# A change to a kernel

A Trainium2 kernel in raw Bass. Each change is traced through the code before it is run; then its result is given, and at the end why.

## The inputs

From the reference program:

~~~python
kernel_name = 'mk_lm_tower_d2_tok_ids1024_r4_42d23b'
~~~

The reference program's inputs, by name, type and shape:

~~~text
x: int32 [8, 512]
L0_tok_U: float32 [25000, 64]
L0_tok_s: float32 [64]
L0_tok_Vt: float32 [64, 256]
L0_attn_W_qkv: float32 [768, 256]
L0_attn_b_qkv: float32 [768]
L0_attn_W_out: float32 [256, 256]
L0_attn_b_out: float32 [256]
L0_ffn_router_w: float32 [256, 8]
L0_ffn_router_b: float32 [8]
L0_ffn_sw1: float32 [256, 512]
L0_ffn_sb1: float32 [512]
L0_ffn_sw2: float32 [512, 256]
L0_ffn_sb2: float32 [256]
L0_ffn_rw1: float32 [8, 256, 512]
L0_ffn_rb1: float32 [8, 512]
L0_ffn_rw2: float32 [8, 512, 256]
L0_ffn_rb2: float32 [8, 256]
L1_attn_qA: float32 [4, 4, 4]
L1_attn_qS: float32 [4, 64, 64]
L1_attn_qb: float32 [256]
L1_attn_kA: float32 [4, 4, 4]
L1_attn_kS: float32 [4, 64, 64]
L1_attn_kb: float32 [256]
L1_attn_vA: float32 [4, 4, 4]
L1_attn_vS: float32 [4, 64, 64]
L1_attn_vb: float32 [256]
L1_attn_oA: float32 [4, 4, 4]
L1_attn_oS: float32 [4, 64, 64]
L1_attn_ob: float32 [256]
L1_attn_g1: float32 [256]
L1_attn_b1: float32 [256]
L1_attn_g2: float32 [256]
L1_attn_b2: float32 [256]
L1_ffn_router_w: float32 [16, 256]
L1_ffn_router_b: float32 [16]
L1_ffn_w1: float32 [1024, 256]
L1_ffn_b1: float32 [1024]
L1_ffn_w2: float32 [256, 1024]
L1_ffn_b2: float32 [256]
~~~

## The kernel

This version passes the check below. Parts that the changes do not touch are left out, as marked.

~~~python
from contextlib import ExitStack
import numpy as np
import concourse.bass as bass
from concourse import mybir
ALU = mybir.AluOpType
ACT = mybir.ActivationFunctionType
AX = mybir.AxisListType
F32 = mybir.dt.float32
BF16 = mybir.dt.bfloat16
I32 = mybir.dt.int32
P = 128
BATCH, SEQ, D = 8, 512, 256
TOKENS = BATCH * SEQ
TILES = TOKENS // P
SEQ_TILES = SEQ // P
DC = D // P
RANK = 64
HEADS, HD = 16, 16
HALF = HEADS // 2
BH = BATCH * HEADS
KEEP = int(SEQ * 0.3)
QK_SCALE = D ** -0.5
PARTS_Q = (0, 0, 0, 1, 1, 1, 2, 2)
PARTS_K = (0, 1, 2, 0, 1, 2, 0, 1)
SLOTS = len(PARTS_Q)
BIG = 2.0 ** 100
WINDOW = 8
# ... lines 28 to 34 stand in the diff
         'v_kept', 'sd', 'ones'],
 'attend': ['half0_loaded', 'half1_loaded', 'scores', 'copied', 'count0', 'count1', 'count2', 'thr1', 'thr2', 'masked', 'pushed',
            'best8', 'replaced', 'over', 'picked', 'exps', 'probs', 'turned', 'moved', 'pv', 'normed', 'needs', 'over_read',
            'small', 'nmaxed'],
 'moe': ['small', 'logits', 'shifted', 'exped', 'weights', 'wT_made', 'wT_kept', 'bias_made', 'bias_added', 'w_loaded0',
         'w_loaded1', 'hidden', 'active', 'made', 'h_unused', 'y_free'],
 'cos': ['loaded', 'built', 'made', 'kept', 'scored', 'mixed', 'summed', 'norm', 'omade', 'oadded'],
 'ffn': ['small', 'w_loaded', 'logits', 'shifted', 'exped', 'mask', 'mT_made', 'mT_kept', 'hidden', 'spread', 'relu', 'masked',
         'made', 'added', 'stored', 'h_unused']}
class Steps:
    def __init__(self, engine, semaphore, base):
        self.engine, self.semaphore, self.base, self.number = engine, semaphore, base, {}
    def did(self, name, operation):
        operation.then_inc(self.semaphore, 1)
        self.number[name] = len(self.number) + 1
    def after(self, name):
        self.engine.wait_ge(self.semaphore, self.base + self.number[name])
    def end(self):
        return self.base + len(self.number)
def load_constants(nc, t, m, sems):
    loaded = sems("const_loaded")
    with nc.Block() as block:
        @block.sync
        def _(sp):
            pairs = [(m.ident[:], t["ident"]), (m.ids[:], t["ids"]), (m.s_col[:], t["s_col"]),
                     (m.vt[:], t["Vt"]), (m.qk_bias[:], t["qk_bias"]), (m.half_mask[:], t["half_mask"]),
                     (m.rank8[:], t["rank8"].to_broadcast((P, 8)))]
# ... lines 62 to 68 left out
        def _(v):
            nc.vector.memset(m.eps[:], LN_EPS)
            nc.vector.memset(m.ones[:], 1.0)
            v.wait_ge(loaded, 16 * 7)
            nc.vector.tensor_scalar(m.qk_bias[:, 0:DC], m.qk_bias[:, 0:DC], QK_SCALE, None, ALU.mult)
def embed(nc, t, m, sems):
    gathered = [sems(f"gathered{g}") for g in range(4)]
    turned, scaled, made, kept = sems("u_turned"), sems("u_scaled"), sems("rows_made"), sems("rows_kept")
    with ExitStack() as c:
        rows = c.enter_context(nc.sbuf_tensor("u_rows", [P, TILES, RANK], F32))
        uT = c.enter_context(nc.sbuf_tensor("uT", [RANK, 2, SEQ], F32))
# ... lines 80 to 83 left out
        def _(pool):
            for i in range(TILES):
                pool.indirect_dma_start(
                    out=rows[:, i, :], out_offset=None, in_=t["U"],
                    in_offset=bass.IndirectOffsetOnAxis(ap=m.ids[:, i:i + 1], axis=0),
                ).then_inc(gathered[i // 8], 16)
        @block.tensor
        def _(pe):
            for g in range(BATCH):
# ... lines 93 to 100 left out
                if g >= 2:
                    pe.wait_ge(kept, 2 * (g - 1))
# ... lines 103 to 114 left out
        def _(act):
            for i in range(0, TILES, 2):
                act.wait_ge(made, i + 2)
                nc.scalar.copy(m.resid[:, i:i + 2, :], psH[:, (i // 2) % 4, :].rearrange("p (n d) -> p n d", n=2)).then_inc(kept, 1)
def norm_stats(nc, v, st, src, mean, var, n=TILES):
# ... lines 120 to 122 left out
    even, odd = st[:, :, 1:2].rearrange("p n a -> p (n a)"), st[:, :, 4:5].rearrange("p n a -> p (n a)")
# ... lines 124 to 135 left out
def norm_turn(nc, m, sems, tag, src, keep, xT, gain=None, shift=None):
    vars_ready, root, rows_ready = sems("vars_ready" + tag), sems("root" + tag), sems("xhat_ready" + tag)
    turned, moved = sems("x_turned" + tag), sems("x_moved" + tag)
    G = 2
    STEPS = TILES // G
    WIDE = 8
    with ExitStack() as c:
        st = c.enter_context(nc.sbuf_tensor("ln_st" + tag, [P, TILES, 6], F32))
# ... lines 144 to 147 left out
        if keep is None:
            ring = c.enter_context(nc.sbuf_tensor("xhat" + tag, [P, 2 * G, D], F32))
        ps = c.enter_context(nc.psum_tensor("psN" + tag, [P, 2, 512], F32))
        block = c.enter_context(nc.Block())
        row = (lambda i: ring[:, i % (2 * G), :]) if keep is None else (lambda i: keep[:, i, :])
        @block.vector
        def _(v):
# ... lines 155 to 159 left out
            for i in range(TILES):
                step = i // G
                if keep is None and i % G == 0 and step >= 2:
                    v.wait_ge(turned, step - 1)
# ... lines 164 to 192 left out
def qkv(nc, t, m, sems):
# ... lines 194 to 196 left out
    with ExitStack() as c:
        sb = lambda n, sh, dt=F32: c.enter_context(nc.sbuf_tensor(n, sh, dt))
# ... lines 199 to 213 left out
        def _(sp):
            sp.dma_start(w[:], t["W_qkvT"].rearrange("(c p) e -> p c e", p=P)).then_inc(w_loaded, 16)
            sp.dma_start(vb[:], t["v_bias"].to_broadcast((P, D))).then_inc(w_loaded, 16)
# ... lines 217 to 224 left out
        def _(pe):
            pe.wait_ge(w_loaded, 32)
            for b in range(BATCH):
# ... lines 228 to 234 left out
                for i in range(SEQ_TILES):
                    for ch in range(DC):
                        mm = nc.tensor.matmul(psV[:, i // 2, (i % 2) * D:(i % 2 + 1) * D],
                                              m.xT[:, ch, bass.ds(b * SEQ + i * P, P)], w[:, ch, 2 * D:3 * D],
# ... lines 239 to 251 left out
        def _(act):
            with act.Fori(0, BATCH) as b:
# ... lines 254 to 266 left out
            nc.scalar.activation(m.step[:], m.step[:], ACT.Sqrt).then_inc(s["sd"], 1)
        @block.gpsimd
        def _(pool):
            with pool.Fori(0, BATCH) as b:
                for j in range(NCH):
                    pool.wait_ge(s["part2"], START + b * NCH + (j + 1))
                    nc.gpsimd.tensor_tensor(parts[:, j, 2, :], rest[:, j, :], parts[:, j, 1, :], ALU.subtract).then_inc(s["part3"], 1)
        @block.vector
        def _(v):
            nc.vector.memset(m.v_aug[:, :, :, HD:HD + 1], 1.0).then_inc(s["ones"], 1)
            v.wait_ge(w_loaded, 32)
            with v.Fori(0, BATCH) as b:
                v.wait_ge(s["stored"], START + 16 * NCH * b)
                v.wait_ge(s["guess"], START + b)
                for j in range(NCH):
# ... lines 282 to 286 left out
                    nc.vector.tensor_tensor(rest[:, j, :], qk[:, j, :], parts[:, j, 0, :], ALU.subtract).then_inc(s["rest1"], 1)
# ... lines 288 to 295 left out
                for i in range(SEQ_TILES):
                    v.wait_ge(s["v_made"], START + b * SEQ_TILES + (i // 2 * 2 + 2))
                    nc.vector.tensor_tensor(m.v_aug[:, bass.ds(b * HEADS, HEADS), i, 0:HD],
                                            psV[:, i // 2, (i % 2) * D:(i % 2 + 1) * D].rearrange("p (h d) -> p h d", h=HEADS),
                                            vb[:].rearrange("p (h d) -> p h d", h=HEADS), ALU.add).then_inc(s["v_kept"], 1)
                v.wait_ge(s["guess"], START + b + 1)
                for ch in range(DC):
                    nc.vector.tensor_copy(m.thr0[:, bass.ds(b * HEADS + ch * HALF, HALF), :],
                                          guess[:, :, ch, 0, :].rearrange("p i h -> p h i"))
                    op = nc.vector.tensor_copy(m.step[:, bass.ds(b * HEADS + ch * HALF, HALF), :],
                                               guess[:, :, ch, 1, :].rearrange("p i h -> p h i"))
                v.drain().then_inc(s["guess_kept"], 1)
# ... lines 308 to 314 stand in the diff
    HB = 2 * BATCH
    with ExitStack() as c:
        sb = lambda n, sh, dt=F32: c.enter_context(nc.sbuf_tensor(n, sh, dt))
        ring = [sb(n, [P, HEADS, SEQ], BF16) for n in ("q_ring", "k_ring")]
        X = sb("X", [P, 2, ST, SEQ])
        E = sb("E", [P, 2, ST, SEQ])
# ... lines 321 to 327 stand in the diff
        cnt = sb("cnt", [P, 3, ST])
        dist = sb("dist", [P, 4, ST])
        nthr = sb("nthr", [P, 4, ST])
        thr = sb("thr", [P, ST])
        top = sb("top", [P, ST])
        slope, wish, sq_d, gap, partner = (sb("upd_" + n, [P, ST]) for n in ("slope", "wish", "sq", "gap", "partner"))
        mv = sb("upd_moves", [P, 3, ST])
        flip = sb("upd_flips", [P, 3, ST], I32)
        c3 = sb("c3", [P, ST])
        need = sb("need", [P, ST])
# ... lines 338 to 344 stand in the diff
        psO = c.enter_context(nc.psum_tensor("psO_at", [P, 512], F32))
        O = psO[:, 0:ST * (HD + 1)].rearrange("p (i d) -> p i d", i=ST)
        over_ps = psO[0:1, 256:256 + 3 * ST]
        block = c.enter_context(nc.Block())
        @block.sync
        def _(sp):
            def load(hb_of, half):
                for which, parts in ((0, PARTS_Q), (1, PARTS_K)):
                    for slot in range(SLOTS):
                        src = m.parts_dram[which][bass.ds(hb_of, 1), parts[slot], half * P:(half + 1) * P, :]
                        sp.dma_start(ring[which][slot * HD:(slot + 1) * HD, half * HALF:(half + 1) * HALF, :],
                                     src.rearrange("o (h d) n -> d (o h) n", d=HD)).then_inc(s[f"half{half}_loaded"], 16)
            load(0, 0)
            load(0, 1)
            with sp.Fori(1, BATCH) as b:
# ... lines 360 to 363 left out
        def _(pe):
# ... lines 365 to 368 left out
            def scores(h, i):
                r = h % HEADS
                return nc.tensor.matmul(psS[:, i, :], ring[0][:, bass.ds(r, 1), i * P:(i + 1) * P].rearrange("p o n -> p (o n)"),
                                        ring[1][:, bass.ds(r, 1), :].rearrange("p o n -> p (o n)"), start=True, stop=True)
# ... lines 373 to 376 left out
            def push_selected(h):
                r = h % HEADS
                for i in range(ST):
                    pe.wait_ge(s["masked"], START + ST * h + (i + 1))
                    nc.tensor.matmul(psS[:, i, :], ring[0][:, bass.ds(r, 1), i * P:(i + 1) * P].rearrange("p o n -> p (o n)"),
                                     ring[1][:, bass.ds(r, 1), :].rearrange("p o n -> p (o n)"), start=True, stop=False)
                    nc.tensor.matmul(psS[:, i, :], push[:], M[:, i, :], start=False, stop=True).then_inc(s["pushed"], 1)
            def next_scores(h):
                ring_ready(h)
                for i in range(ST):
                    pe.wait_ge(s["replaced"], START + ST * (h - 2) + (i + 1))
                    scores(h, i).then_inc(s["scores"], 1)
            def count_over(h):
                pe.wait_ge(s["needs"], START + h + 1)
                if not (isinstance(h, int) and h < 2):
                    pe.wait_ge(s["normed"], START + h - 1)
                nc.tensor.matmul(over_ps, m.ones[:, 0:1], overs[:].rearrange("p a i -> p (a i)"),
                                 start=True, stop=True, skip_group_check=True).then_inc(s["over"], 1)
            def values(h):
                pe.wait_ge(s["moved"], START + ST * (h + 1))
                pe.wait_ge(s["over_read"], START + (BH if isinstance(h, int) and h >= BH - 2 else h + 2))
                if not (isinstance(h, int) and h == 0):
                    pe.wait_ge(s["normed"], START + h)
                for i in range(ST):
                    for j in range(ST):
                        mm = nc.tensor.matmul(O[:, i, :], PT[:, i, j * P:(j + 1) * P],
                                              m.v_aug[:, bass.ds(h, 1), j, :].rearrange("p o d -> p (o d)"),
                                              start=(j == 0), stop=(j == ST - 1), skip_group_check=True)
                mm.then_inc(s["pv"], 1)
            def turn(h, par, tiles):
                for i in tiles:
                    pe.wait_ge(s["moved"], START + ST * h + (1 if i == 3 else 0))
                    pe.wait_ge(s["probs"], START + ST * h + (i + 1))
                    for j in range(ST):
# ... lines 411 to 421 stand in the diff
            first_scores(0)
            for i in range(ST):
                pe.wait_ge(s["copied"], START + i + 1)
                if i == 0:
                    ring_ready(1)
                scores(1, i).then_inc(s["scores"], 1)
            push_selected(0)
            count_over(0)
            next_scores(2)
            with pe.Fori(1, BH // 2 - 1) as pair:
                s0 = pair * 2
                slot(s0, 0)
                slot(s0 + 1, 1)
            slot(BH - 2, 0)
            slot(BH - 1, 1, nxt=False)
            slot(BH, 0, nxt=False)
            slot(BH + 1, 1, prev=False, nxt=False)
        @block.scalar
        def _(act):
            def count(h, par, which):
                if which == 0:
                    pass
                else:
                    act.wait_ge(s[f"thr{which}"], START + h + 1)
                for i in range(ST):
                    if which == 0:
                        act.wait_ge(s["copied"], START + ST * h + (i + 1))
                    bias = m.thr0[:, bass.ds(h, 1), i:i + 1].rearrange("p o i -> p (o i)") if which == 0 else nthr[:, which, i:i + 1]
                    nc.scalar.activation(sgn[:, 1 if which else 0, i, :], X[:, par, i, :], ACT.Sign, bias=bias,
                                         accum_out=cnt[:, which, i:i + 1]).then_inc(s[f"count{which}"], 1)
            def exps(h, par, first=False):
                act.wait_ge(s["nmaxed"], START + h + 1)
                if not first:
                    act.wait_ge(s["turned"], START + ST * (h - 1))
                for i in range(ST):
                    nc.scalar.activation(E[:, par, i, :], X[:, par, i, :], ACT.Exp, bias=nmax[:, par, i:i + 1]).then_inc(s["exps"], 1)
            def move(h):
                act.wait_ge(s["pv"], START + h)
                for i in range(ST):
                    act.wait_ge(s["turned"], START + ST * h + (i + 1))
# ... lines 462 to 470 stand in the diff
            slot(1, 1, False, True)
            with act.Fori(1, BH // 2) as pair:
                s0 = pair * 2
                slot(s0, 0, True)
                slot(s0 + 1, 1, True)
            move(BH - 2)
            move(BH - 1)
        @block.gpsimd
        def _(pool):
            with pool.Fori(0, BH // 2) as pair:
                h0 = pair * 2
# ... lines 482 to 490 stand in the diff
            OFF = (0.0, 0.25, 0.625)
            FAR2 = (WINDOW + 1.0) ** 2
            def row(ap, h):
                return ap[:, bass.ds(h, 1), :].rearrange("p o i -> p (o i)")
            def mask(h, par, i):
                nc.vector.tensor_scalar(M[:, i, :], X[:, par, i, :], thr[:, i:i + 1], None, ALU.is_gt, ALU.add,
                                        accum_out=c3[:, i:i + 1]).then_inc(s["masked"], 1)
            def copy_scores(h, par, i):
# ... lines 499 to 616 stand in the diff
                    st.did("mv2", nc.vector.scalar_tensor_tensor(mv[:, 1, :], sq_d[:], FAR2, wish[:], ALU.is_gt, ALU.mult))
                    st.after("mv2")
# ... lines 619 to 635 stand in the diff
                    st.did("back0", nc.vector.tensor_tensor(mv[:, 2, :], mv[:, 0, :], mv[:, 1, :], ALU.add))
                    distance(st, sl, 2)
# ... lines 638 to 643 stand in the diff
                    st.did("flips", nc.vector.tensor_tensor(flip[:, 2, :], flip[:, 0, :], flip[:, 1, :], ALU.max))
                    st.did("pt", nc.vector.copy_predicated(mv[:, 2, :], flip[:, 1, :], mv[:, 1, :]))
                    st.did("pd", nc.vector.copy_predicated(partner[:], flip[:, 1, :], dist[:, 1, :]))
                if nxt:
                    copy_scores(sl + 1, other, 3)
# ... lines 649 to 675 stand in the diff
                    st.did("thr", nc.vector.tensor_tensor(thr[:], mv[:, 2, :], nthr[:, 2, :], ALU.subtract))
                return st
            v.drain()
            nc.vector.tensor_scalar(push[:], m.ident[:], -BIG, None, ALU.mult)
            for i in range(ST):
# ... lines 681 to 700 stand in the diff
        sb = lambda n, sh, dt=F32: c.enter_context(nc.sbuf_tensor(n, sh, dt))
        w = sb("w_out", [P, DC, D])
        bias = sb("b_out", [P, D])
        aT = sb("attnT", [P, 2, DC, P])
        flat = sb("attn_rows", [P, 2, D])
        psA = c.enter_context(nc.psum_tensor("psA_pr", [P, 2, 512], F32))
        psP = c.enter_context(nc.psum_tensor("psP_pr", [P, 2, 512], F32))
        rows, gathered = flat, sems("pr_rows")
        block = c.enter_context(nc.Block())
        @block.sync
        def _(sp):
            sp.dma_start(w[:], t["W_outT"].rearrange("(c p) e -> p c e", p=P)).then_inc(w_loaded, 16)
            sp.dma_start(bias[:], t["b_out"].to_broadcast((P, D))).then_inc(w_loaded, 16)
        @block.gpsimd
        def _(pool):
            for n in range(TILES):
# ... lines 717 to 719 left out
                nc.gpsimd.tensor_copy(rows[:, n % 2, :].rearrange("p (h d) -> p h d", h=HEADS),
                                      m.heads_out[:, b * HEADS:(b + 1) * HEADS, i, :]).then_inc(gathered, 1)
# ... lines 722 to 744 left out
        def _(v):
            v.wait_ge(w_loaded, 32)
            nc.vector.tensor_tensor(m.resid[:], m.resid[:], bias[:].rearrange("p (o d) -> p o d", o=1).to_broadcast((P, TILES, D)), ALU.add)
            v.drain()
            for n in range(TILES):
                v.wait_ge(made, n + 1)
                nc.vector.tensor_tensor(m.resid[:, n, :], psP[:, n % 2, 0:D], m.resid[:, n, :], ALU.add).then_inc(added, 1)
def top_k_mask(nc, v, act_exp, logits, bias, n, top, work):
    p = work.probs[:, :, 0:n]
    one = lambda ap: ap.rearrange("p (t o) -> p t o", o=1).to_broadcast((P, TILES, n))
    nc.vector.tensor_tensor(p, logits, bias.rearrange("p (o e) -> p o e", o=1).to_broadcast((P, TILES, n)), ALU.add)
    nc.vector.memset(work.probs[:, :, n:n + 8], -2.0)
    v.drain()
    nc.vector.tensor_reduce(work.row[:], p, AX.X, ALU.max)
    v.drain()
    nc.vector.tensor_tensor(p, p, one(work.row[:]), ALU.subtract)
    act_exp()
    nc.vector.tensor_reduce(work.row[:], p, AX.X, ALU.add)
    v.drain()
    nc.vector.reciprocal(work.row[:], work.row[:])
    v.drain()
    nc.vector.tensor_tensor(p, p, one(work.row[:]), ALU.mult)
    v.drain()
    for i in range(TILES):
        nc.vector.max(work.best[:, i, :], work.probs[:, i, 0:n])
# ... lines 770 to 777 left out
        self.probs = sb("probs" + tag, [P, TILES, n + 8])
        self.found = sb("found" + tag, [P, TILES, n + 8])
        self.best = sb("best" + tag, [P, TILES, 8])
        self.row = sb("row" + tag, [P, TILES])
def moe(nc, t, m, sems):
# ... lines 783 to 786 left out
    with ExitStack() as c:
        sb = lambda n, sh, dt=F32: c.enter_context(nc.sbuf_tensor(n, sh, dt))
# ... lines 789 to 802 left out
        with nc.Block() as block:
            @block.sync
            def _(sp):
                for dst, src in ((rw[:], t["router_w"].rearrange("(c p) e -> p c e", p=P)), (rb[:], t["router_b"].to_broadcast((P, EXPERTS))),
                                 (b2s[:], t["sb2"].to_broadcast((P, D))), (b2r[:], t["rb2"]), (b1[:], t["b1_all"])):
                    sp.dma_start(dst, src).then_inc(s["small"], 16)
            @block.tensor
            def _(pe):
                pe.wait_ge(s["small"], START + 16 * 5)
# ... lines 812 to 826 left out
            def _(act):
                act.wait_ge(s["shifted"], START + 1)
                nc.scalar.activation(work.probs[:, :, 0:EXPERTS], work.probs[:, :, 0:EXPERTS], ACT.Exp).then_inc(s["exped"], 1)
# ... lines 830 to 835 left out
            def _(v):
# ... lines 837 to 846 left out
                for i in range(TILES):
                    v.wait_ge(s["bias_made"], START + i + 1)
                    nc.vector.tensor_tensor(m.resid[:, i, :], psY[:, 2 + i % 2, 0:D], m.resid[:, i, :], ALU.add).then_inc(s["bias_added"], 1)
        with nc.Block() as block:
            @block.sync
            def _(sp):
                def load(e, r):
                    sp.dma_start(w1[:, r, :, :], t["w1_all"][bass.ds(e, 1)].rearrange("o (c p) n -> p (o c) n", p=P)).then_inc(s[f"w_loaded{r}"], 16)
                    sp.dma_start(w2[:, r, :, :], t["w2_all"][bass.ds(e, 1)].rearrange("o (c p) n -> p (o c) n", p=P)).then_inc(s[f"w_loaded{r}"], 16)
# ... lines 856 to 913 left out
            def _(v):
                v.drain().then_inc(s["y_free"], 2 * SEQ_TILES)
                v.drain().then_inc(s["h_unused"], 2)
                with v.Fori(0, ALL) as e:
                    for n in range(CH):
                        g = e * CH + n
                        for i in range(SEQ_TILES):
# ... lines 921 to 924 left out
                            nc.vector.scalar_tensor_tensor(m.resid[:, T, :], psY[:, 2 * (n % 2) + i // 2, (i % 2) * D:(i % 2 + 1) * D],
                                                           weight, m.resid[:, T, :], ALU.mult, ALU.add).then_inc(s["y_free"], 1)
                        v.drain().then_inc(s["h_unused"], 1)
def cos_attention(nc, t, m, sems):
    s = m.sem["cos"]
    NAMES = "qkvo"
    with ExitStack() as c:
        sb = lambda n, sh, dt=F32: c.enter_context(nc.sbuf_tensor(n, sh, dt))
# ... lines 933 to 937 left out
        with ExitStack() as c2:
# ... lines 939 to 943 left out
            def _(sp):
                for x, name in enumerate(NAMES):
                    for half in range(2):
                        sp.dma_start(A[half * 64:(half + 1) * 64, x, :, :, :],
                                     t["A_" + name][half:half + 1].to_broadcast((64, PHM * DC * PHM)).rearrange("p (n c j) -> p n c j", n=PHM, c=DC)).then_inc(s["loaded"], 16)
                        sp.dma_start(S[half * 64:(half + 1) * 64, x, :, :], t["S_" + name].rearrange("n k l -> k n l")).then_inc(s["loaded"], 16)
                    sp.dma_start(bias[:, x, :], t["bias_" + name]).then_inc(s["loaded"], 16)
                for x, name in enumerate(("g1", "b1", "g2", "b2")):
                    sp.dma_start(gains[:, x, :], t[name].to_broadcast((P, D))).then_inc(s["loaded"], 16)
# ... lines 953 to 970 left out
        with ExitStack() as c2:
# ... lines 972 to 982 left out
            def _(sp):
                sp.dma_start(cosines[:].rearrange("p a b -> p (a b)"), t["cosines"].to_broadcast((P, BATCH * BATCH))).then_inc(s["norm"], 16)
            @block.tensor
            def _(pe):
                for it in range(SEQ_TILES):
                    for l in range(BATCH):
                        par = l % 2
                        if l < 2:
                            pe.wait_ge(s["kept"], START + 3 * (it * BATCH))
                        else:
                            pe.wait_ge(s["kept"], START + 3 * (it * BATCH + (l - 1)))
# ... lines 994 to 1001 left out
            def _(act):
                with act.Fori(0, SEQ_TILES) as it:
                    act.wait_ge(s["summed"], START + it * BATCH)
                    for l in range(BATCH):
                        act.wait_ge(s["made"], START + it * BATCH + (l + 1))
                        for x, (dst, f) in enumerate(((Q, ACT.Relu), (K, ACT.Relu), (V, ACT.Copy))):
                            nc.scalar.activation(dst[:, l, :], psP[:, 3 * (l % 2) + x, 0:D], f).then_inc(s["kept"], 1)
# ... lines 1009 to 1020 left out
            def _(v):
# ... lines 1022 to 1039 left out
                def collect(it, l):
# ... lines 1041 to 1043 left out
                    row = rows[:, bass.ds(l * SEQ_TILES + it, 1), :].rearrange("p o d -> p (o d)")
                    nc.vector.tensor_tensor(row, row, att[:], ALU.add)
                    v.drain().then_inc(s["summed"], 1)
                with v.Fori(0, SEQ_TILES) as it:
                    v.wait_ge(s["kept"], START + 3 * BATCH * (it + 1))
# ... lines 1049 to 1054 left out
        with ExitStack() as c2:
            psO = c2.enter_context(nc.psum_tensor("psO_cos", [P, 4, 512], F32))
            block = c2.enter_context(nc.Block())
            @block.gpsimd
            def _(pool):
                nc.gpsimd.tensor_tensor(m.resid[:], m.resid[:], rows[:], ALU.add).then_inc(s["norm"], 1)
            @block.tensor
            def _(pe):
                for i in range(TILES):
# ... lines 1064 to 1067 left out
                    nc.tensor.matmul(psO[:, i % 4, 0:D], m.ones[0:1, :], bias[:, 3, :], start=False, stop=True).then_inc(s["omade"], 1)
            @block.vector
            def _(v):
                v.wait_ge(s["norm"], START + 16 + 1)
                for i in range(TILES):
                    v.wait_ge(s["omade"], START + i + 1)
                    nc.vector.tensor_tensor(m.resid[:, i, :], psO[:, i % 4, 0:D], m.resid[:, i, :], ALU.add).then_inc(s["oadded"], 1)
def block_ffn(nc, t, m, sems, out):
    s = m.sem["ffn"]
    MC = OUTF // P
    with ExitStack() as c:
        sb = lambda n, sh, dt=F32: c.enter_context(nc.sbuf_tensor(n, sh, dt))
# ... lines 1080 to 1095 left out
        with nc.Block() as block:
            @block.sync
            def _(sp):
                for dst, src in ((rw[:], t["ffn_rwT"].rearrange("(c p) e -> p c e", p=P)), (rb[:], t["ffn_rb"].to_broadcast((P, BLOCKS))),
                                 (b1[:], t["ffn_b1"]), (b2[:], t["ffn_b2"]), (spread32[:], t["spread"])):
                    sp.dma_start(dst, src).then_inc(s["small"], 16)
# ... lines 1102 to 1104 left out
            def _(pe):
                pe.wait_ge(s["small"], START + 16 * 5)
# ... lines 1107 to 1111 left out
                pe.wait_ge(s["mask"], START + 1)
# ... lines 1113 to 1119 left out
            def _(act):
                act.wait_ge(s["shifted"], START + 1)
                nc.scalar.activation(work.probs[:, :, 0:BLOCKS], work.probs[:, :, 0:BLOCKS], ACT.Exp).then_inc(s["exped"], 1)
                for g in range(BATCH):
                    act.wait_ge(s["mT_made"], START + g + 1)
                    nc.scalar.copy(maskT[:, g * SEQ:(g + 1) * SEQ], psM[0:BLOCKS, g % 2, :]).then_inc(s["mT_kept"], 1)
            @block.vector
            def _(v):
# ... lines 1128 to 1130 left out
                v.wait_ge(s["small"], START + 16 * 5)
# ... lines 1132 to 1135 left out
                v.drain().then_inc(s["mask"], 1)
        with nc.Block() as block:
            @block.tensor
            def _(pe):
                def hidden(n):
                    for mc in range(MC):
                        k = n * MC + mc
                        if not (isinstance(n, int) and n == 0 and mc < 2):
                            pe.wait_ge(s["masked"], START + k - 1)
# ... lines 1145 to 1148 left out
                        nc.tensor.matmul(psM[:, mc % 2, :], spread[:, mc, :], maskT[:, bass.ds(n * SEQ, SEQ)], start=True, stop=True).then_inc(s["spread"], 1)
                def output(n, par):
                    pe.wait_ge(s["masked"], START + (n + 1) * MC)
                    for i in range(SEQ_TILES):
# ... lines 1153 to 1156 left out
                        nc.tensor.matmul(psY[:, i, 0:D], m.ones[0:1, :], b2[:], start=False, stop=True).then_inc(s["made"], 1)
# ... lines 1158 to 1180 left out
            def _(v):
                def mask_hidden(n, k):
                    for mc in range(MC):
                        v.wait_ge(s["relu"], START + n * MC + (mc + 1))
                        v.wait_ge(s["spread"], START + n * MC + (mc + 1))
                        nc.vector.tensor_tensor(H[:, k, mc, :], psM[:, mc % 2, :], H[:, k, mc, :], ALU.mult).then_inc(s["masked"], 1)
                def add_output(n):
                    for i in range(SEQ_TILES):
                        v.wait_ge(s["made"], START + SEQ_TILES * n + (i + 1))
                        row = m.resid[:, bass.ds(n * SEQ_TILES + i, 1), :].rearrange("p o d -> p (o d)")
                        nc.vector.tensor_tensor(row, psY[:, i, 0:D], row, ALU.add).then_inc(s["added"], 1)
# ... lines 1192 to 1204 left out
            def _(sp):
                with sp.Fori(0, BATCH) as n:
                    sp.wait_ge(s["added"], START + SEQ_TILES * (n + 1))
                    sp.dma_start(out_tiles[:, bass.ds(n * SEQ_TILES, SEQ_TILES), :], m.resid[:, bass.ds(n * SEQ_TILES, SEQ_TILES), :]).then_inc(s["stored"], 16)
# ... lines 1209 to 1211 left out
def lm_tower(nc, t, out, stop=None):
# ... lines 1213 to 1222 left out
    with ExitStack() as c:
        sems = lambda n: c.enter_context(nc.semaphore(n))
        sb = lambda st, n, sh, dt=F32: st.enter_context(nc.sbuf_tensor(n, sh, dt))
# ... lines 1226 to 1234 left out
        m.ones = sb(c, "ones", [P, P])
# ... lines 1236 to 1242 left out
            m.thr0 = sb(c0, "thr0", [P, BH, SEQ_TILES])
            m.step = sb(c0, "step", [P, BH, SEQ_TILES])
# ... lines 1245 to 1248 left out
            m.heads_out = sb(c0, "heads_out", [P, BH, SEQ_TILES, HD])
# ... lines 1250 to 1302 left out
~~~

## The check

Each version is built for the chip and then run in the instruction-level simulator with its race detector on. The run must end, and the outputs must be finite and agree with the reference within bounds. A version can fail by a data race, a semaphore race, a deadlock, NaN or inf, wrong values, a read of memory that it has not written, or a refusal by the build. The simulator fills memory that was never written with NaN and refuses most reads of bytes that still belong to an earlier tile. The race detector takes semaphore waits and drains, with what follows from them, as order. Queue order serves between TensorE's matmuls and transposes, except in the row-tile case below; on another engine it does not order a compute instruction's write after an earlier compute instruction's read, whatever the distance. It also counts as data races, when nothing orders them, two engines on one PSUM bank and 32-partition quadrant, reads included; two matmuls from different row tiles of one tiling mode into one bank and quadrant; and two Pool instructions in which different Q7 cores both read or both write the same 16 partitions, the cores being counted from each operand's start partition. A wait on an engine's compute instruction covers its earlier compute instructions. Most reads of SBUF or PSUM bytes last written under another tensor's name are refused, padding included.

## Change 1, to the kernel above

~~~diff
--- before.py
+++ after.py
@@ -28,7 +28,7 @@
 LN_EPS = 1e-5
 EXPERTS, TOP_E, EH = 8, 2, 512
 BLOCKS, BLOCK, TOP_B, OUTF = 16, 64, 4, 1024
-FULL_SLOT = 41
+FULL_SLOT = 42
 PHM = 4
 START = 1
 STAGE_SEMAPHORES = {'qkv': ['proj', 'biased', 'part1', 'rest1', 'part2', 'part3', 'stored', 'squares', 'kstats', 'guess', 'guess_kept', 'v_made',
@@ -308,7 +308,7 @@
             v.wait_ge(s["sd"], START + 1)
             nc.vector.scalar_tensor_tensor(m.thr0[:], m.step[:], -0.545, m.thr0[:], ALU.mult, ALU.subtract)
             v.drain()
-            nc.vector.tensor_scalar(m.step[:], m.step[:], 0.5 / (SEQ * 0.344), None, ALU.mult)
+            nc.vector.tensor_scalar(m.step[:], m.step[:], 0.5 / (SEQ * 0.313), None, ALU.mult)
 def attend(nc, t, m, sems):
     s = m.sem["attend"]
     ST = SEQ_TILES
@@ -321,7 +321,7 @@
         sgn = sb("sgn", [P, 2, ST, SEQ], BF16)
         M = sb("M", [P, ST, SEQ], BF16)
         Z = sb("Z", [P, ST, SEQ])
-        M2 = sb("M2", [P, ST, SEQ], BF16)
+        gate = sb("gate", [P, 1])
         PT = sb("PT", [P, ST, SEQ])
         push = sb("push", [P, P], BF16)
         nmax = sb("nmax", [P, 2, ST])
@@ -338,7 +338,7 @@
         lim = sb("lim", [P, ST, 8])
         best = sb("best", [P, ST, 8])
         overs = sb("overs", [P, 3, ST])
-        code = sb("code", [1, 1], I32)
+        code = sb("code", [1, ST + 1], I32)
         rz = sb("rz", [P, ST, 1])
         psS = c.enter_context(nc.psum_tensor("psS_at", [P, ST, 512], F32))
         psT = c.enter_context(nc.psum_tensor("psPT_at", [P, 3, 512], F32))
@@ -411,11 +411,10 @@
                         tr = nc.tensor.transpose(psT[:, i % 3, j * P:(j + 1) * P], E[:, par, i, j * P:(j + 1) * P], m.ident[:])
                     tr.then_inc(s["turned"], 1)
             def slot(sl, par, prev=True, nxt=True):
-                turn(sl - 2, par, (0, 1, 2))
                 if prev:
                     push_selected(sl - 1)
                     count_over(sl - 1)
-                turn(sl - 2, par, (3,))
+                turn(sl - 2, par, range(ST))
                 if nxt:
                     next_scores(sl + 1)
                 values(sl - 2)
@@ -462,9 +461,9 @@
                     nc.scalar.copy(PT[:, i, :], psT[:, i % 3, :]).then_inc(s["moved"], 1)
             def slot(sl, par, old, early=False):
                 count(sl, par, 0)
+                count(sl, par, 1)
                 if old:
                     move(sl - 2)
-                count(sl, par, 1)
                 exps(sl, par, early)
                 count(sl, par, 2)
             slot(0, 0, False, True)
@@ -482,9 +481,11 @@
                 for k in range(2):
                     h = h0 + k
                     pool.wait_ge(s["exps"], START + ST * (h + 1))
+                    pool.wait_ge(s["picked"], START + h + 1)
+                    nc.gpsimd.tensor_tensor(gate[:], m.ones[:, 0:1], m.ones[:, 0:1], ALU.mult)
                     for i in range(ST):
-                        pool.wait_ge(s["picked"], START + ST * h + (i + 1))
-                        nc.gpsimd.tensor_tensor(E[:, k, i, :], E[:, k, i, :], M2[:, i, :], ALU.mult).then_inc(s["probs"], 1)
+                        nc.gpsimd.scalar_tensor_tensor(E[:, k, i, :], Z[:, i, :], -BIG / 2, E[:, k, i, :],
+                                                       ALU.is_lt, ALU.mult).then_inc(s["probs"], 1)
         @block.vector
         def _(v):
             AIM = KEEP - WINDOW // 2
@@ -499,118 +500,139 @@
                 v.wait_ge(s["scores"], START + ST * h + (i + 1))
                 nc.vector.tensor_scalar(X[:, par, i, :], psS[:, i, :], 1.0, None, ALU.mult, ALU.max,
                                         accum_out=top[:, i:i + 1]).then_inc(s["copied"], 1)
+            def take_best(i):
+                nc.vector.match_replace(Z[:, i, :], best[:, i, :], psS[:, i, :], -BIG).then_inc(s["replaced"], 1)
             def negate_max(h, par):
                 v.wait_ge(s["copied"], START + ST * (h + 1))
                 nc.vector.tensor_scalar(nmax[:, par, :], top[:], -1.0, None, ALU.mult).then_inc(s["nmaxed"], 1)
             def distance(st, h, k):
                 v.wait_ge(s[f"count{k}"], START + ST * (h + 1))
                 st.did(f"dist{k}", nc.vector.tensor_scalar(dist[:, k, :], cnt[:, k, :], SEQ - 2.0 * AIM + OFF[k], None, ALU.add))
-            def add_round(rounds_before):
-                nc.vector.tensor_scalar(need[:], need[:], -float(WINDOW), None, ALU.add)
+            def add_round(i, count):
+                tiles = slice(i, i + count)
+                nc.vector.tensor_scalar(need[:, tiles], need[:, tiles], -float(WINDOW), None, ALU.add)
+                for k in range(i, i + count):
+                    nc.vector.max(best[:, k, :], Z[:, k, :])
                 v.drain()
-                nc.vector.tensor_tensor(lim[:], ranks, needs8, ALU.is_lt)
+                nc.vector.tensor_tensor(lim[:, tiles, :], ranks[:, tiles, :], needs8[:, tiles, :], ALU.is_lt)
                 v.drain()
-                nc.vector.tensor_scalar(lim[:], lim[:], 2 * BIG, -BIG, ALU.mult, ALU.add)
-                for i in range(ST):
-                    nc.vector.max(best[:, i, :], Z[:, i, :])
+                nc.vector.tensor_scalar(lim[:, tiles, :], lim[:, tiles, :], 2 * BIG, -BIG, ALU.mult, ALU.add)
                 v.drain()
-                nc.vector.tensor_tensor(best[:], best[:], lim[:], ALU.min)
+                nc.vector.tensor_tensor(best[:, tiles, :], best[:, tiles, :], lim[:, tiles, :], ALU.min)
                 v.drain()
-                for i in range(ST):
-                    nc.vector.match_replace(Z[:, i, :], best[:, i, :], Z[:, i, :], -BIG)
+                for k in range(i, i + count):
+                    nc.vector.match_replace(Z[:, k, :], best[:, k, :], Z[:, k, :], -BIG)
                 v.drain()
             def rare_rows(par):
-                found = v.value_load(code[0:1, 0:1], min_val=0, max_val=2 ** 30)
+                found = v.value_load(code[0:1, ST:ST + 1], min_val=0, max_val=2 ** 30)
                 with v.If(found > 0):
                     v.drain()
+                    for i in range(ST):
+                        in_tile = v.value_load(code[0:1, i:i + 1], min_val=0, max_val=P)
+                        with v.If(in_tile > 0):
+                            add_round(i, 1)
+                        v.end_ifs()
                     with v.If(found > SERIOUS - 1):
                         nc.vector.memset(need[:], float(KEEP + WINDOW))
                         for i in range(ST):
                             nc.vector.tensor_scalar(Z[:, i, :], X[:, par, i, :], 1.0, None, ALU.mult)
                         v.drain()
-                        with v.Fori(0, -(-KEEP // WINDOW) - 1):
-                            add_round(0)
+                        with v.Fori(0, -(-KEEP // WINDOW)):
+                            add_round(0, ST)
                     v.end_ifs()
-                    add_round(0)
                 v.end_ifs()
             SERIOUS = 1024
             ranks = m.rank8[:].rearrange("p (o e) -> p o e", o=1).to_broadcast((P, ST, 8))
             needs8 = need[:].rearrange("p (i o) -> p i o", o=1).to_broadcast((P, ST, 8))
-            def slot(sl, par, base, prev=True, nxt=True, cur=True, old=True, first=False):
+            def slot(sl, par, base, prev=True, nxt=True, cur=True, old=True):
                 st = Steps(v, s["small"], base)
                 h, other = sl - 1, 1 - par
                 if prev:
                     v.wait_ge(s["small"], base)
-                    for i in range(ST):
-                        mask(h, other, i)
+                    mask(h, other, 0)
+                    mask(h, other, 1)
                 if cur:
                     distance(st, sl, 0)
+                if prev:
+                    mask(h, other, 2)
+                if cur:
+                    st.after("dist0")
+                    st.did("q0", nc.vector.tensor_tensor(sq_d[:], dist[:, 0, :], dist[:, 0, :], ALU.mult))
+                    st.did("x0", nc.vector.tensor_tensor(wish[:], dist[:, 0, :], row(m.step, sl), ALU.mult))
+                if prev:
+                    mask(h, other, 3)
+                if cur:
+                    st.after("x0")
+                    st.did("mv1", nc.vector.scalar_tensor_tensor(mv[:, 0, :], sq_d[:], FAR2, wish[:], ALU.is_gt, ALU.mult))
+                if old:
+                    v.wait_ge(s["pv"], START + sl - 2)
+                    st.did("sum", nc.vector.reciprocal(rz[:], O[:, :, HD:HD + 1]))
                 if prev:
                     v.wait_ge(s["masked"], START + ST * (h + 1))
                     st.did("need", nc.vector.tensor_scalar(need[:], c3[:], -1.0, float(KEEP), ALU.mult, ALU.add))
                 if cur:
-                    st.after("dist0")
-                    st.did("q0", nc.vector.tensor_tensor(sq_d[:], dist[:, 0, :], dist[:, 0, :], ALU.mult))
-                    st.did("x0", nc.vector.tensor_tensor(wish[:], dist[:, 0, :], row(m.step, sl), ALU.mult))
+                    st.after("mv1")
+                    nc.vector.tensor_tensor(nthr[:, 1, :], row(m.thr0, sl), mv[:, 0, :], ALU.subtract).then_inc(s["thr1"], 1)
+                if old:
+                    st.after("sum")
+                    nc.vector.tensor_tensor(m.heads_out[:, bass.ds(sl - 3, 1), :, :].rearrange("p o i d -> p (o i) d"),
+                                            O[:, :, 0:HD], rz[:].to_broadcast((P, ST, HD)), ALU.mult).then_inc(s["normed"], 1)
                 if prev:
                     st.after("need")
                     st.did("below", nc.vector.tensor_tensor(lim[:], ranks, needs8, ALU.is_lt))
                     st.did("over8", nc.vector.tensor_scalar(overs[:, 0, :], need[:], float(WINDOW), None, ALU.is_gt))
                     st.did("over16", nc.vector.tensor_scalar(overs[:, 1, :], need[:], 2.0 * WINDOW, float(SERIOUS), ALU.is_gt, ALU.mult))
-                if cur:
-                    st.after("x0")
-                    st.did("mv1", nc.vector.scalar_tensor_tensor(mv[:, 0, :], sq_d[:], FAR2, wish[:], ALU.is_gt, ALU.mult))
-                if prev:
                     nc.vector.tensor_scalar(overs[:, 2, :], need[:], 0.0, float(SERIOUS), ALU.is_lt, ALU.mult).then_inc(s["needs"], 1)
                     st.after("below")
                     st.did("lim", nc.vector.tensor_scalar(lim[:], lim[:], 2 * BIG, -BIG, ALU.mult, ALU.add))
-                if cur:
-                    st.after("mv1")
-                    nc.vector.tensor_tensor(nthr[:, 1, :], row(m.thr0, sl), mv[:, 0, :], ALU.subtract).then_inc(s["thr1"], 1)
-                if prev:
                     st.after("lim")
                     v.wait_ge(s["pushed"], START + ST * (h + 1))
                 if cur:
                     st.did("slope_1", nc.vector.tensor_scalar(slope[:], row(m.step, sl), 1.0, None, ALU.mult))
                 if prev:
-                    for i in range(ST):
-                        op = nc.vector.max(best[:, i, :], psS[:, i, :])
-                    st.did("best", op)
-                    st.after("best")
-                    st.did("chosen01", nc.vector.tensor_tensor(best[:, 0:2, :], best[:, 0:2, :], lim[:, 0:2, :], ALU.min))
-                    v.wait_ge(s["over"], START + h + 1)
-                    with nc.allow_low_precision(reason="a sum of small whole numbers"):
-                        nc.vector.tensor_reduce(code[:], over_ps, AX.X, ALU.add).then_inc(s["over_read"], 1)
-                    st.after("chosen01")
-                    st.did("chosen23", nc.vector.tensor_tensor(best[:, 2:4, :], best[:, 2:4, :], lim[:, 2:4, :], ALU.min))
-                    for i in range(2):
-                        nc.vector.match_replace(Z[:, i, :], best[:, i, :], psS[:, i, :], -BIG).then_inc(s["replaced"], 1)
-                    st.after("chosen23")
+                    for i in range(ST - 1):
+                        nc.vector.max(best[:, i, :], psS[:, i, :])
                 if cur:
                     distance(st, sl, 1)
                 if prev:
-                    nc.vector.match_replace(Z[:, 2, :], best[:, 2, :], psS[:, 2, :], -BIG).then_inc(s["replaced"], 1)
+                    st.did("best", nc.vector.max(best[:, ST - 1, :], psS[:, ST - 1, :]))
                 if cur:
                     st.after("dist1")
                     st.did("e", nc.vector.tensor_tensor(gap[:], dist[:, 0, :], dist[:, 1, :], ALU.subtract))
                     st.did("pr", nc.vector.tensor_tensor(wish[:], dist[:, 0, :], dist[:, 1, :], ALU.mult))
                     st.did("q1", nc.vector.tensor_tensor(sq_d[:], dist[:, 1, :], dist[:, 1, :], ALU.mult))
+                if prev:
+                    st.after("best")
+                    st.did("chosen01", nc.vector.tensor_tensor(best[:, 0:2, :], best[:, 0:2, :], lim[:, 0:2, :], ALU.min))
+                    v.wait_ge(s["over"], START + h + 1)
+                    with nc.allow_low_precision(reason="sums of small whole numbers"):
+                        st.did("code", nc.vector.tensor_reduce(code[:, ST:ST + 1], over_ps, AX.X, ALU.add))
+                    nc.vector.tensor_copy(code[:, 0:ST], over_ps[:, 0:ST]).then_inc(s["over_read"], 1)
+                    v.wait_ge(s["probs"], START + ST * h)
+                    st.after("chosen01")
+                    st.did("chosen23", nc.vector.tensor_tensor(best[:, 2:4, :], best[:, 2:4, :], lim[:, 2:4, :], ALU.min))
+                    take_best(0)
+                if cur:
                     st.after("e")
                     st.did("re", nc.vector.reciprocal(gap[:], gap[:]))
                     st.after("pr")
                     st.did("flip1", nc.vector.tensor_scalar(flip[:, 0, :], wish[:], 0.0, None, ALU.is_lt))
+                if prev:
+                    take_best(1)
+                    st.after("chosen23")
+                    v.wait_ge(s["over_read"], START + h + 1)
+                if cur:
                     st.after("re")
-                    if prev:
-                        v.wait_ge(s["over_read"], START + h + 1)
                     st.did("r", nc.vector.tensor_tensor(gap[:], gap[:], mv[:, 0, :], ALU.mult))
                 if prev:
-                    if not cur:
-                        v.wait_ge(s["over_read"], START + h + 1)
-                    nc.vector.match_replace(Z[:, 3, :], best[:, 3, :], psS[:, 3, :], -BIG).then_inc(s["replaced"], 1)
+                    take_best(2)
                 if cur:
                     st.after("r")
                     st.did("dp", nc.vector.tensor_copy(partner[:], dist[:, 0, :]))
                     st.did("slope1", nc.vector.copy_predicated(slope[:], flip[:, 0, :], gap[:]))
+                if prev:
+                    take_best(3)
+                if cur:
                     st.after("slope1")
                     st.did("x1", nc.vector.tensor_tensor(wish[:], dist[:, 1, :], slope[:], ALU.mult))
                     st.after("x1")
@@ -619,17 +641,10 @@
                     nc.vector.tensor_tensor(nthr[:, 2, :], nthr[:, 1, :], mv[:, 1, :], ALU.subtract).then_inc(s["thr2"], 1)
                 if prev:
                     rare_rows(other)
+                    v.drain().then_inc(s["picked"], 1)
                 if nxt:
                     copy_scores(sl + 1, other, 0)
                     copy_scores(sl + 1, other, 1)
-                if prev:
-                    if not first:
-                        v.wait_ge(s["probs"], START + ST * h)
-                    v.wait_ge(s["replaced"], START + ST * (h + 1))
-                    for i in range(ST):
-                        nc.vector.tensor_scalar(M2[:, i, :], Z[:, i, :], -BIG / 2, None, ALU.is_lt).then_inc(s["picked"], 1)
-                if nxt:
-                    copy_scores(sl + 1, other, 2)
                 if cur:
                     v.wait_ge(s["thr2"], START + sl + 1)
                     st.did("slope_2", nc.vector.tensor_scalar(slope[:], row(m.step, sl), 1.0, None, ALU.mult))
@@ -638,6 +653,9 @@
                     st.after("dist2")
                     st.did("pr2", nc.vector.tensor_tensor(wish[:], dist[:, 1, :], dist[:, 2, :], ALU.mult))
                     st.did("q2", nc.vector.tensor_tensor(sq_d[:], dist[:, 2, :], dist[:, 2, :], ALU.mult))
+                if nxt:
+                    copy_scores(sl + 1, other, 2)
+                if cur:
                     st.after("pr2")
                     st.did("flip2", nc.vector.tensor_scalar(flip[:, 1, :], wish[:], 0.0, None, ALU.is_lt))
                     st.after("flip2")
@@ -649,27 +667,17 @@
                 if cur:
                     st.after("pd")
                     st.did("e2", nc.vector.tensor_tensor(gap[:], partner[:], dist[:, 2, :], ALU.subtract))
-                if old:
-                    v.wait_ge(s["pv"], START + sl - 1)
-                    st.did("sum", nc.vector.reciprocal(rz[:], O[:, :, HD:HD + 1]))
-                if cur:
                     st.after("e2")
                     st.did("re2", nc.vector.reciprocal(gap[:], gap[:]))
-                if old:
-                    st.after("sum")
-                    nc.vector.tensor_tensor(m.heads_out[:, bass.ds(sl - 2, 1), :, :].rearrange("p o i d -> p (o i) d"),
-                                            O[:, :, 0:HD], rz[:].to_broadcast((P, ST, HD)), ALU.mult).then_inc(s["normed"], 1)
-                if cur:
                     st.after("re2")
                     st.did("r2", nc.vector.tensor_tensor(gap[:], gap[:], mv[:, 2, :], ALU.mult))
-                if cur:
                     st.after("r2")
                 if nxt:
                     negate_max(sl + 1, other)
                 if cur:
                     st.did("slope2", nc.vector.copy_predicated(slope[:], flip[:, 2, :], gap[:]))
                     st.after("slope2")
-                    st.did("x2", nc.vector.scalar_tensor_tensor(wish[:], dist[:, 2, :], 4.0, slope[:], ALU.add, ALU.mult))
+                    st.did("x2", nc.vector.scalar_tensor_tensor(wish[:], dist[:, 2, :], 3.0, slope[:], ALU.add, ALU.mult))
                     st.after("x2")
                     st.did("mv3", nc.vector.scalar_tensor_tensor(mv[:, 2, :], sq_d[:], FAR2, wish[:], ALU.is_gt, ALU.mult))
                     st.after("mv3")
@@ -681,20 +689,19 @@
                 copy_scores(0, 0, i)
             negate_max(0, 0)
             base = slot(0, 0, START, prev=False, old=False).end()
-            base = slot(1, 1, base, old=False, first=True).end()
-            with v.Fori(1, BH // 2 - 1) as pair:
-                even = slot(pair * 2, 0, pair * (2 * FULL_SLOT) + (base - 2 * FULL_SLOT))
-                odd = slot(pair * 2 + 1, 1, pair * (2 * FULL_SLOT) + (base - FULL_SLOT))
+            base = slot(1, 1, base, old=False).end()
+            base = slot(2, 0, base, old=False).end()
+            base = slot(3, 1, base).end()
+            with v.Fori(2, BH // 2 - 1) as pair:
+                even = slot(pair * 2, 0, pair * (2 * FULL_SLOT) + (base - 4 * FULL_SLOT))
+                odd = slot(pair * 2 + 1, 1, pair * (2 * FULL_SLOT) + (base - 3 * FULL_SLOT))
                 assert len(even.number) == len(odd.number) == FULL_SLOT
-            base = base + (BH // 2 - 2) * 2 * FULL_SLOT
+            base = base + (BH // 2 - 3) * 2 * FULL_SLOT
             base = slot(BH - 2, 0, base).end()
             base = slot(BH - 1, 1, base, nxt=False).end()
-            slot(BH, 0, base, nxt=False, cur=False)
-            v.wait_ge(s["pv"], START + BH)
-            v.drain()
-            nc.vector.reciprocal(rz[:], O[:, :, HD:HD + 1])
-            v.drain()
-            nc.vector.tensor_tensor(m.heads_out[:, BH - 1, :, :], O[:, :, 0:HD], rz[:].to_broadcast((P, ST, HD)), ALU.mult).then_inc(s["normed"], 1)
+            base = slot(BH, 0, base, nxt=False, cur=False).end()
+            base = slot(BH + 1, 1, base, prev=False, nxt=False, cur=False).end()
+            slot(BH + 2, 0, base, prev=False, nxt=False, cur=False)
 def project(nc, t, m, sems):
     w_loaded, turned, moved, made, added = (sems("pr_" + k) for k in ("w_loaded", "turned", "moved", "made", "added"))
     with ExitStack() as c:
~~~

### Trace

**1. Hunks in order.**
- FULL_SLOT goes from 41 to 42; the step scale goes from 0.344 to 0.313.
- `M2` is dropped, `gate` [P,1] is new, `code` grows to [1,5].
- PE slot: all four turns now follow push and count.
- ACT slot: `count(…,1)` moves ahead of `move`.
- Pool: one `picked` wait per head, a `gate` write, then scalar_tensor_tensor over `Z` and `E`.
- DVE: `take_best`, per-tile `add_round`, extra value_loads, a reordered slot, `old` now handling head sl-3, `picked` on a drain, 3.0 for 4.0.
- DVE driver: slots 2 and 3 are peeled, and three tail slots are added.

**2. Number of steps.** Full slot:
- dist0, q0, x0, mv1, sum, need, below, over8, over16, lim = 10.
- slope_1, dist1, best, e, pr, q1, chosen01, code, chosen23 = 19.
- re, flip1, r, dp, slope1, x1, mv2 = 26.
- slope_2, back0, dist2, pr2, q2, flip2, flips, pt, pd = 35.
- e2, re2, r2, slope2, x2, mv3, thr = 42.

This matches. The old list gives 41 the same way, without `code`. Pair 2: 168 + base - 168 = base, and odd is base + 42. Pairs 2..62 are 61 = 64 - 3.

**3. Heads covered.** `old` runs in slots 3..130, so heads 0..127. `prev` runs in slots 1..128, so 128 `picked` increments. Pool waits START+h+1, and head 127 needs 128 of them. Both sets are complete.

**4. The psO bank.** Can PE write it while DVE reads O? DVE slot sl reads head sl-3 after `pv` START+sl-2. PE `count_over(sl-1)` waits `normed` START+sl-2, which counts heads 0..sl-3, so it starts after that read. DVE raises `normed` before `needs`, so the wait can be met. In slot 2, count_over(1) waits START+0 and no O read exists yet. `values(sl-2)` waits `over_read` START+sl; the increment sits on the tensor_copy, which follows the reduce, so both reads are covered. In the tail, values(126) wants 128 over_reads, given in slot 128. values(127) wants 127 normed, given in slot 129. Slot 130 waits pv START+128. No overlap remains.

**5. Z between DVE and Pool.** Pool now reads Z where M2 was read. DVE waits `probs` START+ST*h before take_best(0), so Pool has finished head h-1. At h=0 this is START, met at once, and Pool has read nothing. Rare-path writes to Z come later in the same slot. Pool reads after `v.drain().then_inc(s["picked"], 1)`. Both directions are closed.

**6. gate.** It is written each head and read by nobody. Are consecutive writes ordered? `picked` h+1 follows DVE's wait on all probs of head h-1, and those follow the previous gate write. Its input `m.ones` is set in load_constants. All operands start at partition 0, so each Q7 core keeps its own 16 partitions. The Z and E operands of the new instruction lie in SBUF, so the PSUM ban does not touch them. The Trainium skill does not say that Pool refuses scalar_tensor_tensor.

**7. Deadlock around slot sl.** ACT: count0, count1 (thr1 of slot sl), move(sl-2), exps, count2. DVE's thr1 needs count0, the masks and pv START+sl-2. That pv is PE slot sl-1's values(sl-3), needing move(sl-3) from ACT slot sl-1 and over_read from DVE slot sl-1. All are earlier. PE's turn(sl-2) needs probs of head sl-2: exps(sl-2) and picked from slot sl-1. Its i=3 wait needs the first move(sl-2), which follows only count1. DVE reaches count1 without waiting for turns: `pushed` and `over` come before them in PE order. copy_scores(sl+1) waits on next_scores, after the turns, which then have what they need. exps(sl) waits turned through sl-2, and DVE wants count2 only after that. No cycle in a middle slot.

First trips: PE's prelude serves DVE slot 1; slot 2 skips `old`; slot 3 wants pv START+1 from PE slot 2. Last: ACT's move(126) and move(127) pair with PE slots 128 and 129.

**8. ACT reuse.** count1 and count2 share `sgn[:,1]`. count2 waits thr2, after DVE has seen count1. The next count1 waits the next thr1, after DVE saw count2. count0's next trip waits `copied`, issued after distance 0. Ordered by these waits.

**9. DVE scratch in the new order.** pr and q1 overwrite wish and sq_d, read by mv1; `st.after("mv1")` stands before. chosen01 follows `after("best")`, which also covers the unnumbered three maxes and lim. take_best(0) and (1) follow chosen01; (2) and (3) follow chosen23. c3, need, lim, best and rz are rewritten in the next slot after the picked drain. Slots 129 and 130 have no top wait: does rz race? Slot 129 comes after slot 128's drain; slot 130's pv needs values(127), which waited for slot 129's normed. Closed. top is rewritten only after a later small wait; in slot 0, `after("mv2")` does it. X[other] is overwritten after count2 of head sl-1, which covers exps, and after the drain for rare-path reads. M waits on the former `pushed`.

**10. Removed waits.** The `replaced` wait before the M2 ops went with them; the drain replaces it. The `over_read` wait was under cur/not cur and now stands for every `prev` slot, before value_load. It covers the earlier reduce into code[:,4] too. The next slot's code writes come after the drain.

**11. Rare path.** code[0:4] holds row 0 of overs: per-tile counts of need > 8, at most 128, the declared max. code[4] is the total. add_round(i,1) slices need, best, lim and Z alike; each dependent pair has a drain. It first cuts need by 8, so need 9..16 gets the rest. Rows at 8 or less get limits of -BIG and replace -BIG with itself. Serious: need starts at 161, 20 rounds, the last has need 1: 19*8+1 = 153 = KEEP. Values stay exact whatever the threshold guess, so 3.0 and 0.313 affect only how often this path is taken.

**12. Mask value.** Pushed elements are near -2^100 and replaced ones equal -BIG. `Z < -BIG/2` gives 1, times E: same product as with M2.

**13. Build.** Space shrinks by about 4 KiB (M2). Five value_loads per slot over eight traced slots make 40, against six; how registers are released is not shown. The int32 reduce stays inside allow_low_precision. The nested If/end_ifs form already existed.

**14. Weighing.** No fault was found. The riskiest new access is Pool's read of Z against take_best; `v.wait_ge(s["probs"], START + ST * h)` and the picked drain close it. What is left is a builder risk from registers or the Pool instruction. The forecast is a pass.

Verdict before the run: it passes the check (chance of passing: 80 in 100).

### Result

The version was refused by the build.

~~~text
ValueError: I-2216: Engine Pool is invalid for TensorScalarPtr instruction. Must be DVE. A scalar_tensor_tensor runs only on the Vector engine (DVE), and the compiler refuses the program. Use nc.vector.scalar_tensor_tensor
  line 1307, in kernel: lm_tower(nc, t, out)
  line 1257, in lm_tower: attend(nc, t, m, sems)
  line 477, in attend: @block.gpsimd
  line 487, in _: nc.gpsimd.scalar_tensor_tensor(E[:, k, i, :], Z[:, i, :], -BIG / 2, E[:, k, i, :],
~~~

## Trying a fix

The message refuses `nc.gpsimd.scalar_tensor_tensor` at line 487: it becomes a TensorScalarPtr instruction, which Pool cannot run. The change set this off by fusing the compare `Z < -BIG / 2` with the multiply on Pool; before it, Pool ran only `tensor_tensor`. No other printed Pool line uses the fused form. One repair is to weight E from Z with an op Pool runs, without M2. A pushed score is s - 2**100, which fp32 rounds to -BIG, and `match_replace` writes -BIG too; every other Z is an ordinary score. So E * Z is -BIG * E where selected and negligible beside it elsewhere. `values` sums it also against the ones column `HD` of `v_aug`, and `rz` divides by that sum, so -BIG cancels. One multiply adds no dependent pair; a compare on Pool would need a wait or an explicit drain and another op.

~~~diff
--- before.py
+++ after.py
@@ -485,6 +485,5 @@
                     nc.gpsimd.tensor_tensor(gate[:], m.ones[:, 0:1], m.ones[:, 0:1], ALU.mult)
                     for i in range(ST):
-                        nc.gpsimd.scalar_tensor_tensor(E[:, k, i, :], Z[:, i, :], -BIG / 2, E[:, k, i, :],
-                                                       ALU.is_lt, ALU.mult).then_inc(s["probs"], 1)
+                        nc.gpsimd.tensor_tensor(E[:, k, i, :], E[:, k, i, :], Z[:, i, :], ALU.mult).then_inc(s["probs"], 1)
         @block.vector
         def _(v):
~~~

The refused instruction is gone; `tensor_tensor` with `ALU.mult` on Pool passed before. Reads, writes and `probs` counts stay, so no order changes. The new risk is magnitude: at most 153 weights of 2**100 sum below 2**108, with normal reciprocals, and unselected terms are near 2**-100 relative. The vector block is built after the Pool block, so its five value loads per slot or a race there may have been hidden. A pass is likelier than not. Chance of passing: 77 in 100.

The patched version passed the check.

The run confirms that the refusal is gone, that the value loads build, and that weights scaled by -BIG pass the bounds; the patched version was not run on a chip. The patch cures the fault for the check, adds no order, and gives up the exact 0/1 factor of the compare. A DVE compare before `picked` is another place. "Pool ran only `tensor_tensor`" is false: `project` already had `nc.gpsimd.tensor_copy(rows[:, n % 2, :]`.

## Why change 1 failed

The rule that decides the case comes from the build's message: a fused scalar_tensor_tensor is legal on the Vector engine alone, whatever its operands, memory or order. Before the change DVE made the comparison into `M2`, and Pool only multiplied `E` by it with `tensor_tensor`, so these lines never asked Pool for the fused form.

On a chip. The build refuses this version, so no program exists and nothing reaches a chip.

The trace in hindsight. Step 6 went wrong. It reached the right instruction, but after "the PSUM ban does not touch them" left support for the opcode unchecked; operands in SBUF settle only that ban. The printed code offered a warning: every other `scalar_tensor_tensor` is issued through `nc.vector`, while the printed elementwise work on Pool is `tensor_tensor` and `tensor_copy`. That is a warning, not proof, but it left this opcode without a precedent on Pool.

Step 13 left only the release of registers open and did not mention the Pool instruction. Step 14 did name it as a builder risk, yet called the read of `Z` the riskiest new access. Step 1 also miscounts the driver: `slot(BH, 0, ...)` was already there, so two tail slots are added, replacing hand-written code. The count of 42 in step 2 and the 40 value loads against six in step 13 hold. The patched version keeps those loads and passes, so the register risk did not come true.

To carry over. When a change moves fused work to another engine, check that the engine supports that exact instruction, separately from its operands: here Pool takes `tensor_tensor` but the build refuses `scalar_tensor_tensor` there.
